# A change to a kernel

A Trainium2 kernel in raw Bass. Each change is traced through the code before it is run; then its result is given, and at the end why.

## The inputs

From the reference program:

~~~python
kernel_name = 'mk_hybrid_d1_jaxref_r8_07c625'
~~~

The reference program's inputs, by name, type and shape:

~~~text
L0_attn_a_x: float32 [16, 256, 128]
L0_attn_a_wq: float32 [128, 128]
L0_attn_a_wk: float32 [128, 128]
L0_attn_a_wv: float32 [128, 128]
L0_attn_b_w_q: float32 [16, 64, 128]
L0_attn_b_w_k: float32 [16, 64, 128]
L0_attn_b_w_v: float32 [16, 64, 128]
L0_attn_b_w_o: float32 [1024, 128]
L0_ffn_W1: float32 [8, 128, 512]
L0_ffn_b1: float32 [8, 512]
L0_ffn_W2: float32 [8, 512, 128]
L0_ffn_b2: float32 [8, 128]
L0_ffn_Wr: float32 [128, 8]
L0_ffn_br: float32 [8]
~~~

## The kernel

This version passes the check below. Parts that the changes do not touch are left out, as marked.

~~~python
from contextlib import ExitStack
import numpy as np
import concourse.bass as bass
from concourse import mybir
F32 = mybir.dt.float32
F32R = mybir.dt.float32r
BF16 = mybir.dt.bfloat16
I32 = mybir.dt.int32
ALU = mybir.AluOpType
ACT = mybir.ActivationFunctionType
AX = mybir.AxisListType
P = 128
NB, M, D = 16, 256, 128
TPB = M // P
NT = NB * TPB
H, DK = 16, 64
NPAIR = H // 2
E, F = 8, 512
FC = F // P
GROUPS = 2
GB = NB // GROUPS
GT = GB * TPB
NJ = GT + E - 1
NL = GROUPS * NJ
W1W = F + FC
W2W = FC * D + D
RING = 4
EPS = 1e-5
SCALE_A = float(1.0 / np.sqrt(np.float32(D)))
SCALE_B = float(1.0 / np.sqrt(np.float32(DK)))
MASKED, HIGHEST = -3.0e38, 3.4e38
YCHUNKS = ((0, 6), (6, 12), (12, 18), (18, NJ))
XCHUNKS = ((0, 4), (4, NJ))
C_ID, C_UP, C_ONE = 0, P, 2 * P
C_ZERO, C_MASK = 3 * P, 4 * P
C_E8 = 5 * P
C_SCAN = C_E8 + E
C_TILE = C_SCAN + E * GT
C_W = C_TILE + NJ * E
def one_pass(ap):
    return ap.bitcast(F32R)
def ds(i, n=1):
    return bass.ds(i, n)
def fixed(v):
    return isinstance(v, int)
def wait(eng, sem, value):
    if not fixed(value) or value > 0:
        eng.wait_ge(sem, value)
def turns(eng, body, first, last, n=2):
    assert first % n == 0 and last % n == 0
    with eng.Fori(first // n, last // n) as turn:
        for u in range(n):
            body(turn * n + u, u)
def peeled(body, first, last, n=2):
    for s in range(first, last):
        body(s, s % n)
def head_at(h):
    return h ^ 1
VT, VW = 8, M
def expert_steps(eng, step, first=0, beside=None):
    second, tail = NJ // RING * RING, NL // RING * RING
    peeled(step, first, 2 * RING, RING)
    turns(eng, step, 2 * RING, second, RING)
    peeled(step, second, second + RING, RING)
    turns(eng, step, second + RING, tail, RING)
    for s in range(tail, NL + 5):
        step(s, s % RING)
        if beside is not None and NL <= s < NL + 4:
            beside(s - NL)
def has(b, n=NB):
    return not fixed(b) or 0 <= b < n
def build(nc, x, wqk_a, wv_a, rope, w_q, w_k, wv_b, w_o, W1, b1t, W2, b2, Wr, br, cst, out):
    ctx = ExitStack()
    with ctx:
        def sb(name, shape, dt=F32):
            return ctx.enter_context(nc.sbuf_tensor(name, shape, dt))
        def sem(name):
            return ctx.enter_context(nc.semaphore(name))
        xs_dram = [nc.dram_tensor(f"xs_dram{g}", [P * NJ, D], F32, kind="Internal").ap() for g in range(GROUPS)]
        ys_dram = [nc.dram_tensor(f"ys_dram{g}", [P * NJ, D], F32, kind="Internal").ap() for g in range(GROUPS)]
        X = sb("X", [P, NT, D])
        CST = sb("CST", [P, C_W])
        ident = CST[:, C_ID:C_ID + P]
        upperb = sb("upperb", [P, P], BF16)
        onesb = sb("onesb", [P, P], BF16)
        half = sb("half", [P, TPB])
        WQK = sb("WQK", [P, 4, D])
        WVA = sb("WVA", [P, D])
        ROPE = sb("ROPE", [P, 2, 2 * M])
        QKh, QKl = (sb(n, [P, H, D]) for n in ("QKh", "QKl"))
        WVBh, WVBl = (sb(n, [P, H * DK]) for n in ("WVBh", "WVBl"))
        WO = sb("WO", [P, NPAIR, D])
        W1S = sb("W1S", [P, E, W1W])
        W2S = sb("W2S", [P, E, W2W])
        WRS = sb("WRS", [P, E])
        BRS = sb("BRS", [P, E])
        LN = {}
        for n in "AFB":
            LN[n] = {
                "stats": sb(f"stats{n}", [P, 2, TPB, 6]), "mv": sb(f"mv{n}", [P, 2, TPB, 2]),
                "var": sb(f"var{n}", [P, 2, TPB]), "rstd": sb(f"rstd{n}", [P, 2, TPB]),
                "out": LN["A"]["out"] if n == "B" else sb(f"ln{n}", [P, 2, TPB, D]),
                "s_stats": sem(f"ln{n}_stats"), "s_mv": sem(f"ln{n}_mv"), "s_var": sem(f"ln{n}_var"),
                "s_rstd": sem(f"ln{n}_rstd"), "s_out": sem(f"ln{n}_out"),
            }
        TOK = sb("TOK", [P, NT, D])
        XY = sb("XY", [P, NL, D])
        lent = XY[:, NJ:NL, :].rearrange("p j d -> p (j d)")
        xs1 = sb("xs1", [P, 2, D])
        w1b1 = sb("w1b1", [P, 2, W1W])
        xnT = sb("xnT", [P, 2, M])
        rot = w1b1[:, :, 0:2 * M]
        qks = lent[:, 4 * TPB * M:4 * TPB * M + 2 * M]
# ... lines 114 to 128 left out
        WQB = yT[0:DK, 0, :, :].rearrange("p a (c d) -> p (a c) d", c=2)
        WKB = yT[0:DK, 1, :, :].rearrange("p a (c d) -> p (a c) d", c=2)
        WVB = pb.rearrange("p a b -> p (a b)")[:, 0:H * DK]
        yflat = yT.rearrange("p a b m -> p (a b m)")
        w2b2 = yflat[:, 0:RING * W2W].rearrange("p (r w) -> p r w", r=RING)
        hT = yflat[:, RING * W2W:RING * W2W + 2 * F].rearrange("p (a c t) -> p a c t", a=2, c=FC)
        fT = sb("fT", [P, 2, M])
        LG = sb("LG", [P, NT, E])
        GATE = sb("GATE", [P, NT])
        POS = sb("POS", [P, NT], I32)
        TE = sb("TE", [P, NL], I32)
        r_mx = sb("r_mx", [P, GT])
        r_sh = sb("r_sh", [P, GT, E])
        r_ex = sb("r_ex", [P, GT, E])
        r_den = sb("r_den", [P, GT])
        r_eq = sb("r_eq", [P, GT, E])
# ... lines 145 to 161 left out
        PS = ctx.enter_context(nc.psum_tensor("PS", [P, 8, 512], F32))
        s_cst, s_x0, s_x1, s_wa, s_wb, s_wr, s_w1, s_w2, s_xs0 = (
            sem(n) for n in ("cst_in", "x_first_in", "x_rest_in", "w_attn_a_in", "w_attn_b_in", "w_router_in",
                             "w1_in", "w2_in", "xs_zeroed"))
        s_castb, s_zero = sem("consts_cast"), sem("zeros_set")
# ... lines 167 to 169 left out
             "out_ps", "x"))
        r_xT_ps, r_xT, r_tok, r_lg_ps, r_lg = (sem("r_" + n) for n in ("xT_ps", "xT", "tok", "lg_ps", "lg"))
        r_step, r_exp, r_pre_ps = (sem("r_" + n) for n in ("step", "exp", "pre_ps"))
        scattered = [sem(f"scattered{k}") for k in range(4)]
        gathered = [sem(f"gathered{k}") for k in range(4)]
        last_gathered = [sem(f"last_gathered{q}") for q in range(4)]
        xs_in = [[sem(f"xs_in{k}_{c}") for c in range(len(XCHUNKS))] for k in range(4)]
        ys_out = [sem(f"ys_out{k}") for k in range(4)]
        f_in, f_xT_ps, f_xT, f_w, f_h_ps, f_gelu, f_y_ps, f_y = (
            sem("f_" + n) for n in ("in", "xT_ps", "xT", "w", "h_ps", "gelu", "y_ps", "y"))
        b_qk_ps, b_qk, b_qkl, b_wv = (sem(n) for n in ("b_qk_ps", "b_qk", "b_qkl", "b_wv"))
        b_comb, b_xT_ps, b_xT, b_xl, b_v_ps, b_v, b_vl, b_out_ps, b_x = (
            sem("b_" + n) for n in ("comb", "xT_ps", "xT", "xl", "v_ps", "v", "vl", "out_ps", "x"))
        b_g_ps, b_g, b_gl, b_s_ps, b_nb, b_exp, b_rinv, b_p, b_pT_ps, b_pTh, b_pT, b_av, b_y = (
            sem("b_h" + n) for n in ("g_ps", "g", "gl", "s_ps", "nb", "exp", "rinv", "p", "pT_ps", "pTh", "pT", "av", "y"))
        dve_waited, pool_waited = sem("dve_waited"), sem("pool_waited")
        x_done, s_out = sem("x_done"), sem("out_stored")
        block = ctx.enter_context(nc.Block())
        @block.sync
        def _(sp):
            xv = x.rearrange("b (t p) d -> p (b t) d", p=P)
            sp.dma_start(CST[:, :], cst).then_inc(s_cst, 16)
            sp.dma_start(X[:, 0:4, :], xv[:, 0:4, :]).then_inc(s_x0, 16)
            sp.dma_start(WQK[:, :, :], wqk_a).then_inc(s_wa, 16)
            sp.dma_start(ROPE[:, :, :], rope).then_inc(s_wa, 16)
            sp.dma_start(WVA[:, :], wv_a).then_inc(s_wa, 16)
            sp.dma_start(WRS[:, :], Wr).then_inc(s_wr, 16)
            sp.dma_start(BRS[:, :], br.rearrange("(a e) -> a e", a=1).to_broadcast([P, E])).then_inc(s_wr, 16)
            sp.dma_start(X[:, 4:NT, :], xv[:, 4:NT, :]).then_inc(s_x1, 16)
            sp.wait_ge(s_zero, 1)
            for g in range(GROUPS):
                sp.dma_start(xs_dram[g].rearrange("(p j) d -> p j d", p=P), XY[:, 0:NJ, :]).then_inc(s_xs0, 16)
            sp.dma_start(W1S[:, :, 0:F], W1.rearrange("e d f -> d e f")).then_inc(s_w1, 16)
            sp.dma_start(W1S[:, :, F:W1W], b1t).then_inc(s_w1, 16)
            for c in range(FC):
                sp.dma_start(W2S[:, :, c * D:(c + 1) * D],
                             W2[:, c * P:(c + 1) * P, :].rearrange("e p d -> p e d")).then_inc(s_w2, 16)
            sp.dma_start(W2S[:, :, FC * D:W2W], b2.rearrange("(a e) d -> a e d", a=1).to_broadcast([P, E, D])
                         ).then_inc(s_w2, 16)
            sp.dma_start(WQB, w_q.rearrange("h k c -> k h c")).then_inc(s_wb, 16)
            sp.dma_start(WKB, w_k.rearrange("h k c -> k h c")).then_inc(s_wb, 16)
            sp.dma_start(WVB, wv_b).then_inc(s_wb, 16)
            sp.dma_start(WO[:, :, :], w_o.rearrange("(a p) d -> p a d", p=P)).then_inc(s_wb, 16)
            for k in range(4):
                g = k % GROUPS
                xsv = xs_dram[g].rearrange("(p j) d -> p j d", p=P)
                ysv = ys_dram[g].rearrange("(p j) d -> p j d", p=P)
                sp.wait_ge(scattered[k], 16 * GT)
                if k >= GROUPS:
                    sp.wait_ge(gathered[k - GROUPS], 16 * GT)
                for c, (j0, j1) in enumerate(XCHUNKS):
                    sp.dma_start(XY[:, g * NJ + j0:g * NJ + j1, :], xsv[:, j0:j1, :]).then_inc(xs_in[k][c], 16)
                if k % 2 == 1:
                    for kk in (k - 1, k):
                        gg = kk % GROUPS
                        yv = ys_dram[gg].rearrange("(p j) d -> p j d", p=P)
                        for j0, j1 in YCHUNKS:
                            sp.wait_ge(f_y, NJ * kk + j1)
                            sp.dma_start(yv[:, j0:j1, :], XY[:, gg * NJ + j0:gg * NJ + j1, :]).then_inc(ys_out[kk], 16)
            ov = out.rearrange("b (t p) d -> p (b t) d", p=P)
            for q in range(8):
                sp.wait_ge(x_done, q + 1)
                sp.dma_start(ov[:, 4 * q:4 * q + 4, :], X[:, 4 * q:4 * q + 4, :]).then_inc(s_out, 16)
            sp.wait_ge(s_out, 8 * 16)
        @block.gpsimd
        def _(pool):
            nc.gpsimd.memset(XY[:, 0:NJ, :], 0.0).then_inc(s_zero, 1)
            pool.wait_ge(s_castb, 1)
            def rstd(ln, n, slot):
                pool.wait_ge(ln["s_var"], n + 1)
                nc.gpsimd.tensor_tensor(ln["rstd"][:, slot, :], ln["var"][:, slot, :], half[:, :],
                                        ALU.pow).then_inc(ln["s_rstd"], 1)
            def scatter(k, t):
                tile = GT * (k % GROUPS) + t
                nc.gpsimd.indirect_dma_start(
                    out=xs_dram[k % GROUPS], out_offset=bass.IndirectOffsetOnAxis(ap=POS[:, tile:tile + 1], axis=0),
                    in_=TOK[:, tile, :], in_offset=None).then_inc(scattered[k], 16)
            def before_scatters(k):
                pool.wait_ge(r_step, STEPS * (k + 1))
                pool.wait_ge(r_tok, GB * (k + 1))
                if k < GROUPS:
                    pool.wait_ge(s_xs0, 32)
                else:
                    for c in range(len(XCHUNKS)):
                        pool.wait_ge(xs_in[k - GROUPS][c], 16)
            def gather(k, t):
                tile = GT * (k % GROUPS) + t
                nc.gpsimd.indirect_dma_start(
                    out=TOK[:, tile, :], out_offset=None, in_=ys_dram[k % GROUPS],
                    in_offset=bass.IndirectOffsetOnAxis(ap=POS[:, tile:tile + 1], axis=0)
                ).then_inc(gathered[k] if k < 3 else last_gathered[t // 4], 16)
            def attn_a(s, u):
                if has(s):
                    rstd(LN["A"], s, u)
                if has(s - 4):
                    rstd(LN["F"], s - 4, u)
                b = s - 1
                if has(b):
                    pool.wait_ge(a_qks, b + 1)
                    wait(pool, a_rope, b)
                    if fixed(b) and b == 0:
                        pool.wait_ge(s_wa, 48)
                    nc.gpsimd.tensor_tensor(rot[:, 1, :], qks[:, :], ROPE[:, 1, :], ALU.mult).then_inc(a_sin, 1)
            peeled(attn_a, 0, 8)
            turns(pool, attn_a, 8, 14)
# ... lines 275 to 277 left out
                    before_scatters(0)
                for t in range(3 * (s - 14), min(3 * (s - 13), GT)):
                    scatter(0, t)
            before_scatters(1)
            for t in range(GT):
                scatter(1, t)
            pool.wait_ge(ys_out[0], 16 * len(YCHUNKS))
            for t in range(GT):
                gather(0, t)
            def attn_b(s, u, more=None):
                hb, fb = s - 1, s - 2
                for h in range(H):
                    b, hh = (hb, h - 2) if h >= 2 else (fb, h - 2 + H)
                    if has(b):
                        pool.wait_ge(b_rinv, b * H + (hh + 1))
                        pool.sem_inc(pool_waited)
                        nc.gpsimd.tensor_scalar(pb[:, hh % 4, 0:P], pb[:, hh % 4, 0:P], rib[:, hh % 4, 0:1], 1.0,
                                                ALU.mult, ALU.mult)
                        nc.gpsimd.tensor_scalar(pb[:, hh % 4, P:3 * P], pb[:, hh % 4, P:3 * P], rib[:, hh % 4, 1:2],
                                                1.0, ALU.mult, ALU.mult).then_inc(b_p, 1)
                    if h == 12 and has(fb):
                        rstd(LN["F"], fb + NB, u)
                    if h == 6 and has(s):
                        rstd(LN["B"], s, u)
                    if more is not None:
                        more(h)
            def gather1(h):
                if h == 0:
                    pool.wait_ge(ys_out[1], 16 * len(YCHUNKS))
                gather(1, h)
            def scatter2(h):
                if h == 0:
                    before_scatters(2)
                scatter(2, h)
            attn_b(0, 0)
            attn_b(1, 1, gather1)
            peeled(attn_b, 2, 4)
            turns(pool, attn_b, 4, 10)
            attn_b(10, 0)
            attn_b(11, 1, scatter2)
            turns(pool, attn_b, 12, 16)
            peeled(attn_b, 16, 18)
            before_scatters(3)
            for t in range(GT):
                scatter(3, t)
            for k in (2, 3):
                pool.wait_ge(ys_out[k], 16 * len(YCHUNKS))
                for t in range(GT):
                    gather(k, t)
        @block.scalar
        def _(act):
            def router_copies(n, tile, slot, bank):
                act.wait_ge(LN["F"]["s_out"], n + 1)
                nc.scalar.copy(TOK[:, ds(tile, TPB), :], LN["F"]["out"][:, slot, :, :]).then_inc(r_tok, 1)
                act.wait_ge(r_xT_ps, n + 1)
                wait(act, r_lg_ps, n - 1)
                nc.scalar.copy(fT[:, slot, :], PS[:, bank, 0:M]).then_inc(r_xT, 1)
            def attn_a(s, u):
                v = (u + 1) % 2
                b = s - 1
                if has(b):
                    act.wait_ge(a_xT_ps, b + 1)
                    wait(act, a_v_ps, b - 1)
                    nc.scalar.copy(xnT[:, v, :], PS[:, 4, 0:M]).then_inc(a_xT, 1)
                b = s - 5
                if has(b):
                    router_copies(b, TPB * b, v, 7)
                b = s - 3
                if has(b):
                    act.wait_ge(a_pT_ps, b + 1)
                    wait(act, a_out_ps, b - 1)
                    nc.scalar.copy(pTa[:, v, :, :], PS[:, 3, :].rearrange("p (t m) -> p t m", t=TPB)).then_inc(a_pT, 1)
                b = s - 1
                if has(b):
                    act.wait_ge(a_qk_ps, b + 1)
                    wait(act, a_sin, b)
                    nc.scalar.copy(qks[:, :], PS[:, 1, :]).then_inc(a_qks, 1)
                b = s - 2
                if has(b):
                    act.wait_ge(a_nb, b + 1)
                    wait(act, a_pT_ps, b - 1)
                    wait(act, a_rinv, b - 1)
                    for i in range(TPB):
                        last = nc.scalar.activation(pa[:, u, i, :], PS[:, 2, i * M:(i + 1) * M], ACT.Exp,
                                                    bias=nba[:, u, i:i + 1], scale=SCALE_A,
                                                    accum_out=rsa[:, u, i:i + 1])
                    last.then_inc(a_exp, 1)
                b = s - 1
                if has(b):
                    act.wait_ge(a_v_ps, b + 1)
                    wait(act, a_out_ps, b - 1)
                    nc.scalar.copy(va[:, v, :, :], PS[:, 5, 0:TPB * D].rearrange("p (t d) -> p t d", t=TPB)).then_inc(a_v, 1)
            def route(k):
                act.wait_ge(r_step, STEPS * k + SHIFT_STEP)
                nc.scalar.activation(r_ex[:, :, :], r_sh[:, :, :], ACT.Exp).then_inc(r_exp, 1)
            def experts(layer):
                n0 = NL * layer
                def ring(j):
                    return n0 if fixed(j) and j < 2 else n0 + (j - 1)
                def step(s, u):
                    w, v = u % 2, (u + 1) % 2
                    j = s - 2
                    if has(j, NL):
                        act.wait_ge(f_xT_ps, n0 + (j + 1))
                        wait(act, f_h_ps, ring(j))
                        nc.scalar.copy(xsT[:, w, :], PS[:, 2 + w, 0:P]).then_inc(f_xT, 1)
                    j = s - 3
                    if has(j, NL):
                        act.wait_ge(f_h_ps, n0 + (j + 1))
                        wait(act, f_y_ps, ring(j))
                        for c in range(FC):
                            last = nc.scalar.activation(hT[:, v, c, :], PS[:, v, c * P:(c + 1) * P], ACT.Gelu,
                                                        bias=w1b1[:, v, F + c:F + c + 1])
                        last.then_inc(f_gelu, 1)
                route(GROUPS * layer + 1)
                expert_steps(act, step, 0, first_quarter if layer == 0 else None)
            def first_quarter(i):
                attn_b(0, 0, 4 * i, 4 * i + 4)
            def qk_parts(q):
                act.wait_ge(b_qk_ps, q + 1)
                nc.scalar.copy(one_pass(QKh[:, 4 * q:4 * q + 4, :]),
                               PS[:, q % 2, :].rearrange("p (h d) -> p h d", h=4)).then_inc(b_qk, 1)
            def attn_b(s, u, h0=0, h1=H):
                hb, fb, v = s - 1, s - 2, (u + 1) % 2
                for h in range(h0, h1):
                    if h % 2 == 0:
                        b, hh = (hb, h - 5) if h >= 5 else (fb, h - 5 + H)
                        if has(b):
                            pair = hh // 2
                            act.wait_ge(b_av, b * H + (hh + 1))
                            if pair == 0:
                                wait(act, b_out_ps, b - 1)
                            nc.scalar.copy(yT[:, v if b is hb else u, pair, :],
                                                  PS[:, 7, 0:M]).then_inc(b_y, 1)
                    if has(hb):
                        cnt = hb * H + h
                        act.wait_ge(b_g_ps, cnt + 1)
                        wait(act, b_s_ps, cnt - 1)
                        nc.scalar.copy(one_pass(gh[:, h % 2, :]), PS[:, 4 + h % 2, P:M])
                        nc.scalar.copy(g0[:, h % 2, :], PS[:, 4 + h % 2, 0:P]).then_inc(b_g, 1)
                        if h < VT:
                            act.wait_ge(b_v_ps, hb * VT + (h + 1))
                            if h == 0:
                                wait(act, b_av, (hb - 1) * H)
                            to = (one_pass(vh[:, v, :]), v1[:, v, :])[h % 2]
                            nc.scalar.copy(to[:, h // 2 * VW:(h // 2 + 1) * VW], PS[:, 4 + h % 2, M:2 * M]
                                           ).then_inc(b_v, 1)
                    if h == 12 and has(s):
                        act.wait_ge(b_xT_ps, s + 1)
                        wait(act, b_s_ps, (s - 1) * H)
                        nc.scalar.copy(one_pass(xh[:, u, :]), PS[:, 4, M:2 * M])
                        nc.scalar.copy(xnT[:, u, :], PS[:, 4, M:2 * M]).then_inc(b_xT, 1)
                    b, hh = (hb, h - 3) if h >= 3 else (fb, h - 3 + H)
                    if has(b):
                        cnt = b * H + hh
                        act.wait_ge(b_pT_ps, cnt + 1)
                        wait(act, b_av, cnt - 1)
                        nc.scalar.copy(one_pass(pTh[:, hh % 2, :]), PS[:, 2 + hh % 2, 0:M]).then_inc(b_pTh, 1)
                    b, hh = (hb, h - 1) if h >= 1 else (fb, H - 1)
                    if has(b):
                        cnt = b * H + hh
                        act.wait_ge(b_nb, cnt + 1)
                        wait(act, b_pT_ps, cnt - 3)
                        wait(act, b_rinv, cnt - 3)
                        r = hh % 4
                        nc.scalar.activation(pb[:, r, 0:P], PS[:, hh % 2, 0:P], ACT.Exp, bias=nbb[:, r, 0:1],
                                             scale=-1.0, accum_out=rsb[:, r, 0:1])
                        nc.scalar.activation(pb[:, r, P:3 * P], PS[:, hh % 2, P:3 * P], ACT.Exp, bias=nbb[:, r, 1:2],
                                             scale=-1.0, accum_out=rsb[:, r, 1:2]).then_inc(b_exp, 1)
                    if h == 14 and has(fb):
                        router_copies(fb + NB, TPB * fb, u, 6)
# ... lines 449 to 453 left out
                attn_a(s, s % 2)
                if s >= NB + 1:
                    qk_parts(s - (NB + 1))
            act.wait_ge(s_wb, 64)
            nc.scalar.copy(one_pass(WVBh[:, :]), WVB).then_inc(b_wv, 1)
            experts(0)
            act.wait_ge(ys_out[1], 16 * len(YCHUNKS))
            peeled(attn_b, 1, 4)
            turns(act, attn_b, 4, 10)
            route(2)
            turns(act, attn_b, 10, 16)
            peeled(attn_b, 16, 18)
            experts(1)
        @block.vector
        def _(dve):
# ... lines 469 to 471 left out
            nc.vector.memset(half[:, :], -0.5).then_inc(s_castb, 1)
            def bn_stats(ln, n, tile, slot):
                dve.sem_inc(dve_waited)
                for i in range(TPB):
                    last = nc.vector.bn_stats(ln["stats"][:, slot, i, :], X[:, ds(tile + i), :])
                last.then_inc(ln["s_stats"], 1)
            def bn_aggr(ln, n, slot):
                dve.wait_ge(ln["s_stats"], n + 1)
                dve.sem_inc(dve_waited)
                for i in range(TPB):
                    last = nc.vector.bn_aggr(ln["mv"][:, slot, i, :], ln["stats"][:, slot, i, :])
                last.then_inc(ln["s_mv"], 1)
            def norm_var(ln, n, slot):
                dve.wait_ge(ln["s_mv"], n + 1)
                nc.vector.tensor_scalar(ln["var"][:, slot, :], ln["mv"][:, slot, :, 1], EPS, None,
                                        ALU.add).then_inc(ln["s_var"], 1)
            def norm_stats(ln, n, tile, slot):
                bn_stats(ln, n, tile, slot)
                bn_aggr(ln, n, slot)
                norm_var(ln, n, slot)
            def norm_apply(ln, n, tile, slot):
                dve.wait_ge(ln["s_rstd"], n + 1)
                for i in range(TPB):
                    last = nc.vector.tensor_scalar(ln["out"][:, slot, i, :], X[:, ds(tile + i), :],
                                                   ln["mv"][:, slot, i, 0:1], ln["rstd"][:, slot, i:i + 1],
                                                   ALU.subtract, ALU.mult)
                last.then_inc(ln["s_out"], 1)
            def logits(n, tile, bank):
                dve.wait_ge(r_lg_ps, n + 1)
                nc.vector.tensor_tensor(LG[:, ds(tile, TPB), :],
                                        PS[:, bank, M:M + TPB * E].rearrange("p (t e) -> p t e", t=TPB),
                                        BRS[:, None, :].to_broadcast([P, TPB, E]), ALU.add).then_inc(r_lg, 1)
            def attn_a(s, u):
                v = (u + 1) % 2
# ... lines 506 to 522 left out
                if has(b):
                    dve.wait_ge(a_x, b + 1)
                    wait(dve, r_tok, b - 1)
                    norm_stats(LN["F"], b, TPB * b, u)
                b = s - 3
# ... lines 528 to 543 left out
                if has(b):
# ... lines 545 to 548 left out
                    dve.wait_ge(a_max, b + 1)
                    nc.vector.tensor_scalar(nba[:, u, :], mxa[:, u, :], -SCALE_A, None, ALU.mult).then_inc(a_nb, 1)
                b = s - 1
                if has(b):
# ... lines 553 to 558 left out
                if has(b):
                    if fixed(b) and b == 0:
                        dve.wait_ge(s_wr, 32)
                    logits(b, TPB * b, 7)
            def route(k, between=None):
                g = k % GROUPS
                t0 = g * GT
                lg = LG[:, t0:t0 + GT, :]
                done = [STEPS * k]
                def then(ins):
                    done[0] += 1
                    ins.then_inc(r_step, 1)
                    if between is not None and done[0] % PACE == 0:
                        n = done[0] % STEPS // PACE
                        between((n if n else PACED) - 1)
                    dve.wait_ge(r_step, done[0])
                def over_e(ap):
                    return ap.unsqueeze(2).to_broadcast([P, GT, E])
                dve.wait_ge(r_lg, GB * (k + 1))
                then(nc.vector.reduce_max(r_mx[:, :], lg, AX.X))
                then(nc.vector.tensor_tensor(r_sh[:, :, :], lg, over_e(r_mx[:, :]), ALU.subtract))
# ... lines 580 to 624 left out
            def experts(layer):
                n0 = NL * layer
                def ring(j):
                    return n0 if fixed(j) and j < 2 else n0 + (j - 1)
                def step(s, u):
                    v, w, r = (u + 1) % 2, u % 2, u % RING
                    if has(s - 2, NL):
                        e = dve.value_load(TE[0:1, ds(s - 2)], min_val=0, max_val=E - 1)
                    j = s - 5
                    if has(j, NL):
                        n = n0 + j
                        dve.wait_ge(f_y_ps, n + 1)
                        nc.vector.tensor_tensor(XY[:, ds(j), :], PS[:, 6 + v, 0:D],
                                                w2b2[:, (u - 5) % RING, FC * D:W2W], ALU.add).then_inc(f_y, 1)
                    j = s - 2
                    if has(j, NL):
                        n = n0 + j
                        if fixed(j) and j == 0 and layer == 0:
                            dve.wait_ge(s_w1, 32)
                            dve.wait_ge(s_w2, 16 * (FC + 1))
                            dve.wait_ge(b_qk_ps, 4)
                        wait(dve, f_h_ps, ring(j))
                        wait(dve, f_gelu, ring(j))
                        nc.vector.tensor_copy(w1b1[:, w, :], W1S[:, ds(e), :])
                        wait(dve, f_y, n0 if fixed(j) and j < RING else n0 + (j - (RING - 1)))
                        nc.vector.tensor_copy(w2b2[:, (u - 2) % RING, :], W2S[:, ds(e), :]).then_inc(f_w, 1)
                    j = s
                    if has(j, NL):
                        for kk in range(GROUPS):
                            for c, (j0, _) in enumerate(XCHUNKS):
                                if fixed(j) and j == (kk * NJ if kk else j0):
                                    dve.wait_ge(xs_in[GROUPS * layer + kk][c], 16)
                        wait(dve, f_xT_ps, ring(j))
                        nc.vector.tensor_copy(xs1[:, w, :], XY[:, ds(j), :]).then_inc(f_in, 1)
                route(GROUPS * layer + 1, lambda i: step(i, i % RING))
                expert_steps(dve, step, PACED, first_quarter if layer == 0 else None)
            def first_quarter(i):
                attn_b(0, 0, 4 * i, 4 * i + 4)
            def qk_parts(q):
                dve.wait_ge(b_qk, q + 1)
                nc.vector.tensor_tensor(one_pass(QKl[:, 4 * q:4 * q + 4, :]),
                                        PS[:, q % 2, :].rearrange("p (h d) -> p h d", h=4),
                                        QKh[:, 4 * q:4 * q + 4, :], ALU.subtract).then_inc(b_qkl, 1)
            def combine(tile, s_inc):
                for i in range(TPB):
                    last = nc.vector.scalar_tensor_tensor(
                        out=X[:, ds(tile + i), :], in0=TOK[:, ds(tile + i), :], scalar=GATE[:, ds(tile + i)],
                        in1=X[:, ds(tile + i), :], op0=ALU.mult, op1=ALU.add)
                if s_inc is not None:
                    last.then_inc(s_inc, 1)
            def attn_b(s, u, h0=0, h1=H):
                hb, fb, v = s - 1, s - 2, (u + 1) % 2
                for h in range(h0, h1):
# ... lines 678 to 714 left out
                    if h == 9 and has(fb):
                        dve.wait_ge(b_out_ps, fb + 1)
                        nc.vector.tensor_tensor(X[:, ds(TPB * fb, TPB), :],
                                                PS[:, 6, 0:TPB * D].rearrange("p (t d) -> p t d", t=TPB),
                                                X[:, ds(TPB * fb, TPB), :], ALU.add).then_inc(b_x, 1)
                    if h == 10 and has(fb):
                        dve.wait_ge(b_x, fb + 1)
                        dve.wait_ge(r_tok, fb + (NB - 1))
                        bn_stats(LN["F"], fb + NB, TPB * fb, u)
                    if h == 11 and has(fb):
# ... lines 725 to 727 left out
                    if h == 13 and has(fb):
                        norm_apply(LN["F"], fb + NB, TPB * fb, u)
                    if h == 15 and has(fb):
                        logits(fb + NB, TPB * fb, 6)
                    if h == 3 and has(s):
                        if fixed(s) and s in (0, GB):
                            dve.wait_ge(gathered[s // GB], 16 * GT)
                        combine(TPB * s, b_comb)
                    if h == 4 and has(s):
                        dve.wait_ge(b_comb, s + 1)
                        wait(dve, b_xT_ps, s - 1)
                        bn_stats(LN["B"], s, TPB * s, u)
                    if h == 5 and has(s):
# ... lines 741 to 754 left out
                attn_a(s, s % 2)
                if s >= NB + 1:
                    qk_parts(s - (NB + 1))
            experts(0)
            dve.wait_ge(b_wv, 1)
            nc.vector.tensor_tensor(one_pass(WVBl[:, :]), WVB, WVBh[:, :], ALU.subtract).then_inc(b_qkl, 1)
            dve.wait_ge(ys_out[1], 16 * len(YCHUNKS))
            peeled(attn_b, 1, 4)
            turns(dve, attn_b, 4, 8)
            peeled(attn_b, 8, 10)
            route(2)
            turns(dve, attn_b, 10, 16)
            peeled(attn_b, 16, 18)
            experts(1)
            dve.wait_ge(gathered[2], 16 * GT)
            for q in range(8):
                if q >= 4:
                    dve.wait_ge(last_gathered[q - 4], 64)
                for b in range(2):
                    combine(4 * q + TPB * b, x_done if b == 1 else None)
        @block.tensor
        def _(pe):
            mm, tr = nc.tensor.matmul, nc.tensor.transpose
            def split(ps, lhs, rhs):
                mm(ps, one_pass(lhs[0]), one_pass(rhs[0]), start=True, stop=False)
                mm(ps, one_pass(lhs[0]), one_pass(rhs[1]), start=False, stop=False)
                return mm(ps, one_pass(lhs[1]), one_pass(rhs[0]), start=False, stop=True)
            def router_T(n, slot, bank):
                pe.wait_ge(LN["F"]["s_out"], n + 1)
                for i in range(TPB):
                    last = tr(PS[:, bank, i * P:(i + 1) * P], LN["F"]["out"][:, slot, i, :], ident)
                last.then_inc(r_xT_ps, 1)
            def router(n, slot, bank):
                pe.wait_ge(r_xT, n + 1)
                for i in range(TPB):
                    last = mm(PS[:, bank, M + i * E:M + (i + 1) * E], fT[:, slot, i * P:(i + 1) * P], WRS[:, :],
                              start=True, stop=True)
                last.then_inc(r_lg_ps, 1)
            def attn_a(s, u):
                v = (u + 1) % 2
                b = s - 1
                if has(b):
                    pe.wait_ge(LN["A"]["s_out"], b + 1)
                    wait(pe, a_xT, b)
                    for i in range(TPB):
# ... lines 800 to 856 left out
            def route(k):
                bank = ROUTE_BANKS[k]
                pe.wait_ge(r_step, STEPS * k + HOT_STEP)
                if k == 2:
                    pe.wait_ge(r_lg, GB * (k + 1))
                hot = r_hot[:, :, :].rearrange("p e t -> p (e t)")
                mm(PS[:, bank, 0:E * GT], upperb[:, :], hot, start=True, stop=True)
                mm(PS[:, bank, E * GT:2 * E * GT], onesb[:, :], hot, start=True, stop=True).then_inc(r_pre_ps, 1)
                if k % GROUPS == 0:
                    pe.wait_ge(r_step, STEPS * k + READ_STEP)
            def experts(layer):
                n0 = NL * layer
                def ring(j):
                    return n0 if fixed(j) and j < 2 else n0 + (j - 1)
                def step(s, u):
                    v, w, r = (u + 1) % 2, u % 2, u % RING
                    j = s - 1
                    if has(j, NL):
                        n = n0 + j
                        pe.wait_ge(f_in, n + 1)
                        wait(pe, f_xT, ring(j))
                        tr(PS[:, 2 + v, 0:P], xs1[:, v, :], ident).then_inc(f_xT_ps, 1)
                    j = s - 3
                    if has(j, NL):
                        n = n0 + j
                        pe.wait_ge(f_xT, n + 1)
                        pe.wait_ge(f_w, n + 1)
                        wait(pe, f_gelu, ring(j))
                        for c in range(FC):
                            last = mm(PS[:, v, c * P:(c + 1) * P], w1b1[:, v, c * P:(c + 1) * P], xsT[:, v, :],
                                      start=True, stop=True)
                        last.then_inc(f_h_ps, 1)
                    j = s - 4
                    if has(j, NL):
                        n = n0 + j
                        pe.wait_ge(f_gelu, n + 1)
                        wait(pe, f_y, ring(j))
                        for c in range(FC):
                            last = mm(PS[:, 6 + w, 0:D], hT[:, w, c, :], w2b2[:, r, c * D:(c + 1) * D],
                                      start=c == 0, stop=c == FC - 1)
                        last.then_inc(f_y_ps, 1)
                route(GROUPS * layer + 1)
                expert_steps(pe, step, 0, first_quarter if layer == 0 else None)
            def first_quarter(i):
                attn_b(0, 0, 4 * i, 4 * i + 4)
# ... lines 902 to 911 left out
            def attn_b(s, u, h0=0, h1=H):
                hb, fb, v = s - 1, s - 2, (u + 1) % 2
                def scores(b, hh, slot):
                    cnt = b * H + hh
                    pe.wait_ge(b_g, cnt + 1)
# ... lines 917 to 922 left out
                def transposes(b, hh):
                    cnt = b * H + hh
                    pe.wait_ge(b_p, cnt + 1)
                    wait(pe, b_pT, cnt - 1)
                    for c in range(3):
                        last = tr(PS[:, 2 + hh % 2, c * P:(c + 1) * P], pb[:, hh % 4, c * P:(c + 1) * P], ident)
                    last.then_inc(b_pT_ps, 1)
                def product(b, hh, slot):
                    cnt = b * H + hh
                    pe.wait_ge(b_pT, cnt + 1)
# ... lines 933 to 945 left out
                for h in range(h0, h1):
# ... lines 947 to 964 left out
                    if h == 12 and has(s):
                        pe.wait_ge(LN["B"]["s_out"], s + 1)
                        for i in range(TPB):
                            last = tr(PS[:, 4, M + i * P:M + (i + 1) * P], LN["B"]["out"][:, u, i, :], ident)
# ... lines 969 to 1011 left out
            experts(0)
            pe.wait_ge(f_y, 2 * NJ)
            pe.wait_ge(b_qkl, 5)
            peeled(attn_b, 1, 4)
# ... lines 1016 to 1020 left out
STEPS, SHIFT_STEP, HOT_STEP, READ_STEP = 28, 2, 6, 9
ROUTE_BANKS = (7, 5, 6, 5)
PACE = 4
PACED = STEPS // PACE
_OUT = (NB, M, D)
def tables():
    i = np.arange(D // 2, dtype=np.float32)
    theta = np.power(np.float32(10000.0), (np.float32(-2.0) * (i - np.float32(1.0)) / np.float32(D)).astype(np.float32))
    ang = (np.arange(M, dtype=np.float32)[:, None] * theta[None, :].astype(np.float32)).astype(np.float32)
    cos, sin = np.cos(ang).T, np.sin(ang).T
    rope = np.zeros((P, 2, 2, M), np.float32)
    rope[0::2, 0], rope[1::2, 0] = cos[:, None, :], cos[:, None, :]
    rope[0::2, 1], rope[1::2, 1] = sin[:, None, :], -sin[:, None, :]
    cst = np.zeros((P, C_W), np.float32)
    r = np.arange(P)
    cst[:, C_ID:C_ID + P] = np.eye(P)
    cst[:, C_UP:C_UP + P] = r[:, None] < r[None, :]
    cst[:, C_ONE:C_ONE + P] = 1.0
    cst[:, C_ZERO:C_ZERO + P] = 0.0
    cst[:, C_MASK:C_MASK + P] = np.where(r[:, None] < r[None, :], MASKED, 0.0)
    cst[:, C_E8:C_E8 + E] = E - np.arange(E)
    cst[:, C_SCAN:C_SCAN + E * GT] = (np.arange(E * GT) % GT != 0)
    cst[:, C_TILE:C_TILE + NJ * E] = np.arange(NJ * E) // E
    return rope.reshape(P, 2, 2 * M), cst
def kernel(**inputs):
    import concourse.bacc as _bacc
    from concourse.bass_utils import run_bass_kernel_spmd as _run
    a = {n.replace("L0_", ""): np.asarray(v) for n, v in inputs.items()}
    swap = np.arange(D) ^ 1
    wq, wk = a["attn_a_wq"].T, a["attn_a_wk"].T
    rope, cst = tables()
    arrays = {
        "x": a["attn_a_x"],
        "wqk_a": np.stack([wq, wq[:, swap], wk, wk[:, swap]], axis=1),
        "wv_a": a["attn_a_wv"].T,
        "rope": rope,
        "w_q": a["attn_b_w_q"],
        "w_k": a["attn_b_w_k"],
        "wv_b": a["attn_b_w_v"].reshape(H * DK, D).T,
# ... lines 1060 to 1070 left out
    args = [nc.dram_tensor(n, v.shape, mybir.dt.from_np(v.dtype), kind="ExternalInput").ap()
            for n, v in arrays.items()]
    out = nc.dram_tensor("out_dram", _OUT, F32, kind="ExternalOutput").ap()
# ... lines 1074 to 1077 left out
~~~

## The check

Each version is built for the chip and then run in the instruction-level simulator with its race detector on. The run must end, and the outputs must be finite and agree with the reference within bounds. A version can fail by a data race, a semaphore race, a deadlock, NaN or inf, wrong values, a read of memory that it has not written, or a refusal by the build. The simulator fills memory that was never written with NaN and refuses most reads of bytes that still belong to an earlier tile. The race detector takes semaphore waits and drains, with what follows from them, as order. Queue order serves between TensorE's matmuls and transposes, except in the row-tile case below; on another engine it does not order a compute instruction's write after an earlier compute instruction's read, whatever the distance. It also counts as data races, when nothing orders them, two engines on one PSUM bank and 32-partition quadrant, reads included; two matmuls from different row tiles of one tiling mode into one bank and quadrant; and two Pool instructions in which different Q7 cores both read or both write the same 16 partitions, the cores being counted from each operand's start partition. A wait on an engine's compute instruction covers its earlier compute instructions. Most reads of SBUF or PSUM bytes last written under another tensor's name are refused, padding included.

## Change 1, to the kernel above

~~~diff
--- before.py
+++ after.py
@@ -22,6 +22,8 @@
 GT = GB * TPB
 NJ = GT + E - 1
 NL = GROUPS * NJ
+DI = D + 1
+NONE = GT * P
 W1W = F + FC
 W2W = FC * D + D
 RING = 4
@@ -29,7 +31,7 @@
 SCALE_A = float(1.0 / np.sqrt(np.float32(D)))
 SCALE_B = float(1.0 / np.sqrt(np.float32(DK)))
 MASKED, HIGHEST = -3.0e38, 3.4e38
-YCHUNKS = ((0, 6), (6, 12), (12, 18), (18, NJ))
+LENT = 20
 XCHUNKS = ((0, 4), (4, NJ))
 C_ID, C_UP, C_ONE = 0, P, 2 * P
 C_ZERO, C_MASK = 3 * P, 4 * P
@@ -69,15 +71,15 @@
             beside(s - NL)
 def has(b, n=NB):
     return not fixed(b) or 0 <= b < n
-def build(nc, x, wqk_a, wv_a, rope, w_q, w_k, wv_b, w_o, W1, b1t, W2, b2, Wr, br, cst, out):
+def build(nc, ids, x, wqk_a, wv_a, rope, w_q, w_k, wv_b, w_o, W1, b1t, W2, b2, Wr, br, cst, out):
     ctx = ExitStack()
     with ctx:
         def sb(name, shape, dt=F32):
             return ctx.enter_context(nc.sbuf_tensor(name, shape, dt))
         def sem(name):
             return ctx.enter_context(nc.semaphore(name))
-        xs_dram = [nc.dram_tensor(f"xs_dram{g}", [P * NJ, D], F32, kind="Internal").ap() for g in range(GROUPS)]
-        ys_dram = [nc.dram_tensor(f"ys_dram{g}", [P * NJ, D], F32, kind="Internal").ap() for g in range(GROUPS)]
+        xs_dram = [nc.dram_tensor(f"xs_dram{k}", [P * NJ, DI], F32, kind="Internal").ap() for k in range(4)]
+        yt_dram = [nc.dram_tensor(f"yt_dram{k}", [NONE + 1, D], F32, kind="Internal").ap() for k in range(4)]
         X = sb("X", [P, NT, D])
         CST = sb("CST", [P, C_W])
         ident = CST[:, C_ID:C_ID + P]
@@ -103,8 +105,8 @@
                 "s_stats": sem(f"ln{n}_stats"), "s_mv": sem(f"ln{n}_mv"), "s_var": sem(f"ln{n}_var"),
                 "s_rstd": sem(f"ln{n}_rstd"), "s_out": sem(f"ln{n}_out"),
             }
-        TOK = sb("TOK", [P, NT, D])
-        XY = sb("XY", [P, NL, D])
+        TOK = sb("TOK", [P, NT, DI])
+        XY = sb("XY", [P, NL, DI])
         lent = XY[:, NJ:NL, :].rearrange("p j d -> p (j d)")
         xs1 = sb("xs1", [P, 2, D])
         w1b1 = sb("w1b1", [P, 2, W1W])
@@ -135,6 +137,7 @@
         fT = sb("fT", [P, 2, M])
         LG = sb("LG", [P, NT, E])
         GATE = sb("GATE", [P, NT])
+        IDS = sb("IDS", [P, NT + NJ], I32)
         POS = sb("POS", [P, NT], I32)
         TE = sb("TE", [P, NL], I32)
         r_mx = sb("r_mx", [P, GT])
@@ -173,8 +176,9 @@
         scattered = [sem(f"scattered{k}") for k in range(4)]
         gathered = [sem(f"gathered{k}") for k in range(4)]
         last_gathered = [sem(f"last_gathered{q}") for q in range(4)]
+        s_ids = sem("numbers_in")
         xs_in = [[sem(f"xs_in{k}_{c}") for c in range(len(XCHUNKS))] for k in range(4)]
-        ys_out = [sem(f"ys_out{k}") for k in range(4)]
+        returned, lent_returned = [sem(f"returned{k}") for k in range(4)], sem("lent_returned")
         f_in, f_xT_ps, f_xT, f_w, f_h_ps, f_gelu, f_y_ps, f_y = (
             sem("f_" + n) for n in ("in", "xT_ps", "xT", "w", "h_ps", "gelu", "y_ps", "y"))
         b_qk_ps, b_qk, b_qkl, b_wv = (sem(n) for n in ("b_qk_ps", "b_qk", "b_qkl", "b_wv"))
@@ -189,6 +193,7 @@
         def _(sp):
             xv = x.rearrange("b (t p) d -> p (b t) d", p=P)
             sp.dma_start(CST[:, :], cst).then_inc(s_cst, 16)
+            sp.dma_start(IDS[:, :], ids).then_inc(s_ids, 16)
             sp.dma_start(X[:, 0:4, :], xv[:, 0:4, :]).then_inc(s_x0, 16)
             sp.dma_start(WQK[:, :, :], wqk_a).then_inc(s_wa, 16)
             sp.dma_start(ROPE[:, :, :], rope).then_inc(s_wa, 16)
@@ -196,9 +201,9 @@
             sp.dma_start(WRS[:, :], Wr).then_inc(s_wr, 16)
             sp.dma_start(BRS[:, :], br.rearrange("(a e) -> a e", a=1).to_broadcast([P, E])).then_inc(s_wr, 16)
             sp.dma_start(X[:, 4:NT, :], xv[:, 4:NT, :]).then_inc(s_x1, 16)
-            sp.wait_ge(s_zero, 1)
-            for g in range(GROUPS):
-                sp.dma_start(xs_dram[g].rearrange("(p j) d -> p j d", p=P), XY[:, 0:NJ, :]).then_inc(s_xs0, 16)
+            sp.wait_ge(s_zero, 3)
+            for k in range(4):
+                sp.dma_start(xs_dram[k].rearrange("(p j) d -> p j d", p=P), XY[:, 0:NJ, :]).then_inc(s_xs0, 16)
             sp.dma_start(W1S[:, :, 0:F], W1.rearrange("e d f -> d e f")).then_inc(s_w1, 16)
             sp.dma_start(W1S[:, :, F:W1W], b1t).then_inc(s_w1, 16)
             for c in range(FC):
@@ -212,20 +217,21 @@
             sp.dma_start(WO[:, :, :], w_o.rearrange("(a p) d -> p a d", p=P)).then_inc(s_wb, 16)
             for k in range(4):
                 g = k % GROUPS
-                xsv = xs_dram[g].rearrange("(p j) d -> p j d", p=P)
-                ysv = ys_dram[g].rearrange("(p j) d -> p j d", p=P)
+                xsv = xs_dram[k].rearrange("(p j) d -> p j d", p=P)
                 sp.wait_ge(scattered[k], 16 * GT)
-                if k >= GROUPS:
-                    sp.wait_ge(gathered[k - GROUPS], 16 * GT)
                 for c, (j0, j1) in enumerate(XCHUNKS):
                     sp.dma_start(XY[:, g * NJ + j0:g * NJ + j1, :], xsv[:, j0:j1, :]).then_inc(xs_in[k][c], 16)
                 if k % 2 == 1:
                     for kk in (k - 1, k):
-                        gg = kk % GROUPS
-                        yv = ys_dram[gg].rearrange("(p j) d -> p j d", p=P)
-                        for j0, j1 in YCHUNKS:
-                            sp.wait_ge(f_y, NJ * kk + j1)
-                            sp.dma_start(yv[:, j0:j1, :], XY[:, gg * NJ + j0:gg * NJ + j1, :]).then_inc(ys_out[kk], 16)
+                        sp.wait_ge(returned[kk], 16 * (NJ - LENT if kk == 1 else NJ))
+                        if kk == 1:
+                            sp.wait_ge(lent_returned, 16 * LENT)
+                        ytv = yt_dram[kk][0:NONE, :].rearrange("(t p) d -> p t d", p=P)
+                        t0 = GT * (kk % GROUPS)
+                        for q in range(4) if kk == 3 else (0,):
+                            a, b = (4 * q, 4 * q + 4) if kk == 3 else (0, GT)
+                            sp.dma_start(TOK[:, t0 + a:t0 + b, 0:D], ytv[:, a:b, :]).then_inc(
+                                last_gathered[q] if kk == 3 else gathered[kk], 16)
             ov = out.rearrange("b (t p) d -> p (b t) d", p=P)
             for q in range(8):
                 sp.wait_ge(x_done, q + 1)
@@ -233,7 +239,10 @@
             sp.wait_ge(s_out, 8 * 16)
         @block.gpsimd
         def _(pool):
-            nc.gpsimd.memset(XY[:, 0:NJ, :], 0.0).then_inc(s_zero, 1)
+            nc.gpsimd.memset(XY[:, 0:NJ, 0:D], 0.0).then_inc(s_zero, 1)
+            pool.wait_ge(s_ids, 16)
+            nc.gpsimd.tensor_copy(XY[:, 0:NJ, D].bitcast(I32), IDS[:, NT:NT + NJ]).then_inc(s_zero, 1)
+            nc.gpsimd.tensor_copy(TOK[:, :, D].bitcast(I32), IDS[:, 0:NT]).then_inc(s_zero, 1)
             pool.wait_ge(s_castb, 1)
             def rstd(ln, n, slot):
                 pool.wait_ge(ln["s_var"], n + 1)
@@ -242,22 +251,21 @@
             def scatter(k, t):
                 tile = GT * (k % GROUPS) + t
                 nc.gpsimd.indirect_dma_start(
-                    out=xs_dram[k % GROUPS], out_offset=bass.IndirectOffsetOnAxis(ap=POS[:, tile:tile + 1], axis=0),
+                    out=xs_dram[k], out_offset=bass.IndirectOffsetOnAxis(ap=POS[:, tile:tile + 1], axis=0),
                     in_=TOK[:, tile, :], in_offset=None).then_inc(scattered[k], 16)
             def before_scatters(k):
                 pool.wait_ge(r_step, STEPS * (k + 1))
                 pool.wait_ge(r_tok, GB * (k + 1))
-                if k < GROUPS:
-                    pool.wait_ge(s_xs0, 32)
-                else:
-                    for c in range(len(XCHUNKS)):
-                        pool.wait_ge(xs_in[k - GROUPS][c], 16)
-            def gather(k, t):
-                tile = GT * (k % GROUPS) + t
-                nc.gpsimd.indirect_dma_start(
-                    out=TOK[:, tile, :], out_offset=None, in_=ys_dram[k % GROUPS],
-                    in_offset=bass.IndirectOffsetOnAxis(ap=POS[:, tile:tile + 1], axis=0)
-                ).then_inc(gathered[k] if k < 3 else last_gathered[t // 4], 16)
+                pool.wait_ge(s_xs0, 64)
+            def give_back(k):
+                for j in range(NJ):
+                    tile = NJ * (k % GROUPS) + j
+                    pool.wait_ge(f_y, NJ * k + j + 1)
+                    nc.gpsimd.indirect_dma_start(
+                        out=yt_dram[k],
+                        out_offset=bass.IndirectOffsetOnAxis(ap=XY[:, tile, D:DI].bitcast(I32), axis=0),
+                        in_=XY[:, tile, 0:D], in_offset=None).then_inc(
+                            lent_returned if k == 1 and j < LENT else returned[k], 16)
             def attn_a(s, u):
                 if has(s):
                     rstd(LN["A"], s, u)
@@ -281,9 +289,8 @@
             before_scatters(1)
             for t in range(GT):
                 scatter(1, t)
-            pool.wait_ge(ys_out[0], 16 * len(YCHUNKS))
-            for t in range(GT):
-                gather(0, t)
+            give_back(0)
+            give_back(1)
             def attn_b(s, u, more=None):
                 hb, fb = s - 1, s - 2
                 for h in range(H):
@@ -301,17 +308,12 @@
                         rstd(LN["B"], s, u)
                     if more is not None:
                         more(h)
-            def gather1(h):
-                if h == 0:
-                    pool.wait_ge(ys_out[1], 16 * len(YCHUNKS))
-                gather(1, h)
             def scatter2(h):
                 if h == 0:
                     before_scatters(2)
                 scatter(2, h)
             attn_b(0, 0)
-            attn_b(1, 1, gather1)
-            peeled(attn_b, 2, 4)
+            peeled(attn_b, 1, 4)
             turns(pool, attn_b, 4, 10)
             attn_b(10, 0)
             attn_b(11, 1, scatter2)
@@ -320,15 +322,13 @@
             before_scatters(3)
             for t in range(GT):
                 scatter(3, t)
-            for k in (2, 3):
-                pool.wait_ge(ys_out[k], 16 * len(YCHUNKS))
-                for t in range(GT):
-                    gather(k, t)
+            give_back(2)
+            give_back(3)
         @block.scalar
         def _(act):
             def router_copies(n, tile, slot, bank):
                 act.wait_ge(LN["F"]["s_out"], n + 1)
-                nc.scalar.copy(TOK[:, ds(tile, TPB), :], LN["F"]["out"][:, slot, :, :]).then_inc(r_tok, 1)
+                nc.scalar.copy(TOK[:, ds(tile, TPB), 0:D], LN["F"]["out"][:, slot, :, :]).then_inc(r_tok, 1)
                 act.wait_ge(r_xT_ps, n + 1)
                 wait(act, r_lg_ps, n - 1)
                 nc.scalar.copy(fT[:, slot, :], PS[:, bank, 0:M]).then_inc(r_xT, 1)
@@ -457,7 +457,7 @@
             act.wait_ge(s_wb, 64)
             nc.scalar.copy(one_pass(WVBh[:, :]), WVB).then_inc(b_wv, 1)
             experts(0)
-            act.wait_ge(ys_out[1], 16 * len(YCHUNKS))
+            act.wait_ge(lent_returned, 16 * LENT)
             peeled(attn_b, 1, 4)
             turns(act, attn_b, 4, 10)
             route(2)
@@ -634,7 +634,7 @@
                     if has(j, NL):
                         n = n0 + j
                         dve.wait_ge(f_y_ps, n + 1)
-                        nc.vector.tensor_tensor(XY[:, ds(j), :], PS[:, 6 + v, 0:D],
+                        nc.vector.tensor_tensor(XY[:, ds(j), 0:D], PS[:, 6 + v, 0:D],
                                                 w2b2[:, (u - 5) % RING, FC * D:W2W], ALU.add).then_inc(f_y, 1)
                     j = s - 2
                     if has(j, NL):
@@ -655,7 +655,7 @@
                                 if fixed(j) and j == (kk * NJ if kk else j0):
                                     dve.wait_ge(xs_in[GROUPS * layer + kk][c], 16)
                         wait(dve, f_xT_ps, ring(j))
-                        nc.vector.tensor_copy(xs1[:, w, :], XY[:, ds(j), :]).then_inc(f_in, 1)
+                        nc.vector.tensor_copy(xs1[:, w, :], XY[:, ds(j), 0:D]).then_inc(f_in, 1)
                 route(GROUPS * layer + 1, lambda i: step(i, i % RING))
                 expert_steps(dve, step, PACED, first_quarter if layer == 0 else None)
             def first_quarter(i):
@@ -668,7 +668,7 @@
             def combine(tile, s_inc):
                 for i in range(TPB):
                     last = nc.vector.scalar_tensor_tensor(
-                        out=X[:, ds(tile + i), :], in0=TOK[:, ds(tile + i), :], scalar=GATE[:, ds(tile + i)],
+                        out=X[:, ds(tile + i), :], in0=TOK[:, ds(tile + i), 0:D], scalar=GATE[:, ds(tile + i)],
                         in1=X[:, ds(tile + i), :], op0=ALU.mult, op1=ALU.add)
                 if s_inc is not None:
                     last.then_inc(s_inc, 1)
@@ -731,7 +731,7 @@
                         logits(fb + NB, TPB * fb, 6)
                     if h == 3 and has(s):
                         if fixed(s) and s in (0, GB):
-                            dve.wait_ge(gathered[s // GB], 16 * GT)
+                            dve.wait_ge(gathered[s // GB], 16)
                         combine(TPB * s, b_comb)
                     if h == 4 and has(s):
                         dve.wait_ge(b_comb, s + 1)
@@ -758,7 +758,7 @@
             experts(0)
             dve.wait_ge(b_wv, 1)
             nc.vector.tensor_tensor(one_pass(WVBl[:, :]), WVB, WVBh[:, :], ALU.subtract).then_inc(b_qkl, 1)
-            dve.wait_ge(ys_out[1], 16 * len(YCHUNKS))
+            dve.wait_ge(lent_returned, 16 * LENT)
             peeled(attn_b, 1, 4)
             turns(dve, attn_b, 4, 8)
             peeled(attn_b, 8, 10)
@@ -766,10 +766,10 @@
             turns(dve, attn_b, 10, 16)
             peeled(attn_b, 16, 18)
             experts(1)
-            dve.wait_ge(gathered[2], 16 * GT)
+            dve.wait_ge(gathered[2], 16)
             for q in range(8):
                 if q >= 4:
-                    dve.wait_ge(last_gathered[q - 4], 64)
+                    dve.wait_ge(last_gathered[q - 4], 16)
                 for b in range(2):
                     combine(4 * q + TPB * b, x_done if b == 1 else None)
         @block.tensor
@@ -1049,7 +1049,10 @@
     swap = np.arange(D) ^ 1
     wq, wk = a["attn_a_wq"].T, a["attn_a_wk"].T
     rope, cst = tables()
+    ids = np.full((P, NT + NJ), NONE, np.int32)
+    ids[:, 0:NT] = (np.arange(NT) % GT * P)[None, :] + np.arange(P)[:, None]
     arrays = {
+        "ids": ids,
         "x": a["attn_a_x"],
         "wqk_a": np.stack([wq, wq[:, swap], wk, wk[:, swap]], axis=1),
         "wv_a": a["attn_a_wv"].T,
~~~

### Trace

1. Hunks in order.
- Constants: `DI = 129`, `NONE = 2048`, `LENT = 20` added; `YCHUNKS` removed. GT = 16, NJ = 23, NL = 46.
- `build` gains `ids`; `xs_dram` becomes four [2944, 129] buffers; `ys_dram` becomes four `yt_dram` [2049, 128].
- `TOK`, `XY` get rows of 129; `lent` grows with them; `IDS` [128, 55] I32 is new.
- Semaphores: `s_ids`, `returned`, `lent_returned` are new; `ys_out` goes.
- SP: loads `IDS`, waits `s_zero` 3, zeroes four buffers, drops the chunked store, loads `TOK` back plainly from `yt_dram`.
- Pool: memset of columns 0:D, two id copies; `give_back` replaces the gathers; `give_back(0)` and `give_back(1)` stand before `attn_b(0, 0)`, and 2 and 3 stand at the end.
- ACT and DVE: slices 0:D; waits on `lent_returned` 320, `gathered` 16, `last_gathered` 16.
- Host: `ids` array.

2. Initial ids. Are the id columns written before any scatter reads them? Pool waits `s_ids` 16, copies ids to `XY[:, 0:NJ, D]` and `TOK[:, :, D]`, and each copy increments `s_zero`. SP's `sp.wait_ge(s_zero, 3)` needs all three Pool instructions, so the four zero DMAs read a complete XY. Scatters wait `pool.wait_ge(s_xs0, 64)`, that is 4 DMAs x 16, which also carries the TOK copy through SP. The values are at most 2048, exact in an fp32 datapath, and the bitcasts keep 4 bytes. Both operands are in SBUF, legal for Pool. That wait of 64 closes it.

3. Scatter and load. Rows carry 129 elements on both sides: `TOK[:, tile, :]` to `xs_dram[k]`, then to `XY[:, g*NJ+j, :]`. With one DRAM buffer per k, the old waits on `gathered[k-2]` and `xs_in[k-2]` protected reuse that no longer happens in DRAM. Reuse of XY remains: load k = 2 overwrites tiles 0 to 22, read by `give_back(0)`. SP passed `returned[0]` 368 and, for kk = 1, `returned[1]` 48 with `lent_returned` 320, in its k = 1 turn, before issuing k = 2. Counts: `give_back(1)` sends j = 0..19 to `lent_returned` (20 x 16) and j = 20..22 to `returned[1]` (3 x 16). They match.

4. Return into TOK. SP writes `TOK[:, t0+a:t0+b, 0:D]`. The scatter sources were read before `scattered[k]` reached 256, which SP waited for. Every token id 0..2047 of a group appears once, so rows 0..2047 of `yt_dram` are all written before the load; row 2048 is not loaded. `gathered[k]` gets one increment of 16, and the waits are now 16; for k = 3 each `last_gathered[q]` also gets one. These agree.

5. Row `NONE`. Padding rows carry 2048: 2944 - 2048 = 896 of them per k. Several `give_back` DMAs therefore write row 2048, with nothing waiting between them, and one DMA names it repeatedly. The Trainium skill's DMA page says a repeated scatter index leaves one writer's data, and that DMAs are not ordered by sharing an engine. The row is never read, so values are safe. Whether the detector follows the actual indirect rows is not shown by the printed lines; the suspicion of a DRAM race stays open as a possible fault.

6. Lent region. 20 tiles x 129 = 2580 elements, and `qks` ends at 2048 + 512 = 2560. The other users of `lent` stand in left-out lines, so whether LENT covers them all is not settled here.

7. Pool's new place in the program. Before, Pool waited only for `ys_out[0]` before `attn_b(0, 0)`, which needed `f_y` up to 23. Now it runs `give_back(1)` first. Its last trip, j = 22, waits `f_y >= NJ*1 + 22 + 1 = 46`. Does anything that produces the 46th `f_y` need Pool's `attn_b(0, 0)`?

8. DVE is the only producer of `f_y`: in `step(s)`, j = s - 5. The 46th increment is j = 45, at s = 50. `expert_steps`: tail = 46 // 4 * 4 = 44, so the last loop covers s = 44..50, with `beside(s - NL)` at s = 46, 47, 48, 49. Layer 0 passes `first_quarter`, so DVE runs `attn_b(0, 0, 0, 4)` after step 46, (4, 8) after 47, (8, 12) after 48, (12, 16) after 49. Step 50 comes only after all sixteen h of `attn_b(0, 0)`.
By trips: after step 46, f_y = 42; after 47, 43; after 48, 44; after 49, 45; after 50, 46.

9. What does DVE wait for inside `attn_b(0, 0)`? At h = 3 it waits `gathered[0]` 16. That needs `returned[0]` 368, for which Pool needs f_y 23, long passed; this closes. At h = 4 it does `bn_stats(LN["B"], 0, ...)`, and at h = 5 a branch for `has(s)` follows, partly left out. PE's own `attn_b(0, 0)` at h = 12 waits `LN["B"]["s_out"] >= 1`, so DVE's normalisation of batch 0 belongs to this same phase. `norm_apply` begins with `dve.wait_ge(ln["s_rstd"], n + 1)`.
The exact h of the LN B call is in left-out lines 741 to 754. The printed consumer at PE h = 12, and the next phase's use of `xh` by hb = 0, place it in `attn_b(s)` after h = 5.

10. Who increments LN B's `s_rstd`? Only Pool's `rstd`, called as `if h == 6 and has(s): rstd(LN["B"], s, u)`. For s = 0 that is in `attn_b(0, 0)`, which follows `give_back(1)` in Pool's in-order stream. Pool is then held at `f_y >= 45` or 46, at the latest at 46.

11. The cycle: DVE stands at LN B `s_rstd >= 1` with f_y at most 45, step 50 unissued. Pool stands in `give_back(1)`, with `rstd(LN["B"], 0)` behind it. Could another engine break it? PE's h = 12 wait needs DVE's `s_out`; ACT's h = 12 wait `b_xT_ps >= 1` needs PE; SP waits `lent_returned` and `returned[1]` from Pool. PE's last expert output, j = 45 at s = 49, is issued before its beside call, so `f_y_ps` is available, but DVE never reaches it. Nothing outside the cycle increments either semaphore.

12. Remaining places, briefly. `lent_returned` 320 and the `2 * NJ` wait on PE lie after the stuck point. The SBUF growth is 46 x 4 + 32 x 4 + 55 x 4 = 532 bytes plus padding, small.

13. Weighing. Step 11 occurs on every schedule, given DVE's normalisation of batch 0 in its own phase. Step 5's race on row 2048 is possible but depends on unseen detector behaviour; it would be reached earlier in the run, and ranks below the certain fault. The forecast is that Pool waits for one of the last expert tiles while DVE, before that tile, waits for Pool's reciprocal square root: a hang.

Verdict before the run: it deadlocks (chance of passing: 5 in 100).

### Result

The version failed with a data race.

~~~text
RaceCondition: Single-core race (core 0)
WRITE(yt_dram0) without proper synchronization with prior op WRITE(yt_dram0) that updates returned0 to 48, but this WRITE only waited on returned0 >= 0. Both are SDMA packets (numbered per (queue, engine) ring, over the whole run, in the order their producers registered them): prior is packets on SWDGE queue 0 (qPoolDynamic) engines 7,8,9,10,11,12,13,14,15 (#34 on engine 0); current is packets on SWDGE queue 0 (qPoolDynamic) engines 8,9,10,11,12,13,14,15 (#36 on engine 0): the two DMAs spray these bytes over their engines differently (or the simulator does not know which engine moves which byt [cut]
Prior Instruction I-341 :  PL DMACopy out=[dt.float32@yt_dram0_set:[[128, 2049], [1, 128]]] in=[dt.float32@XY_set+258:[[5934, 128], [1, 128]], dt.int32@XY_set+386:[[5934, 128], [1, 1]], R[Pool_last_index_339]] queue=qPoolDynamic mode=Copy oob_is_err=True cce_op=AluOpType.bypass single_packet=False ant_dge_precooked=False  update:S[returned0]+=16
Current Instruction I-349 :  PL DMACopy out=[dt.float32@yt_dram0_set:[[128, 2049], [1, 128]]] in=[dt.float32@XY_set+516:[[5934, 128], [1, 128]], dt.int32@XY_set+644:[[5934, 128], [1, 1]], R[Pool_last_index_347]] queue=qPoolDynamic mode=Copy oob_is_err=True cce_op=AluOpType.bypass single_packet=False ant_dge_precooked=False  update:S[returned0]+=16
~~~

## Trying a fix

Step 5: trips j = 2 (`XY` offset 258, I-341, `returned0` to 48) and j = 4 (offset 516, I-349) both write row `NONE` of `yt_dram0` unordered. Each padding slot needs its own row. Steps 7 to 11 separately require Pool's `attn_b(0, 0)` before `f_y` 46.

~~~diff
--- before.py
+++ after.py
@@ -80,5 +80,5 @@
             return ctx.enter_context(nc.semaphore(name))
         xs_dram = [nc.dram_tensor(f"xs_dram{k}", [P * NJ, DI], F32, kind="Internal").ap() for k in range(4)]
-        yt_dram = [nc.dram_tensor(f"yt_dram{k}", [NONE + 1, D], F32, kind="Internal").ap() for k in range(4)]
+        yt_dram = [nc.dram_tensor(f"yt_dram{k}", [NONE + P * NJ, D], F32, kind="Internal").ap() for k in range(4)]
         X = sb("X", [P, NT, D])
         CST = sb("CST", [P, C_W])
@@ -258,6 +258,6 @@
                 pool.wait_ge(r_tok, GB * (k + 1))
                 pool.wait_ge(s_xs0, 64)
-            def give_back(k):
-                for j in range(NJ):
+            def give_back(k, j0=0, j1=NJ):
+                for j in range(j0, j1):
                     tile = NJ * (k % GROUPS) + j
                     pool.wait_ge(f_y, NJ * k + j + 1)
@@ -291,5 +291,5 @@
                 scatter(1, t)
             give_back(0)
-            give_back(1)
+            give_back(1, 0, LENT)
             def attn_b(s, u, more=None):
                 hb, fb = s - 1, s - 2
@@ -314,4 +314,5 @@
                 scatter(2, h)
             attn_b(0, 0)
+            give_back(1, LENT, NJ)
             peeled(attn_b, 1, 4)
             turns(pool, attn_b, 4, 10)
@@ -1051,4 +1052,5 @@
     rope, cst = tables()
     ids = np.full((P, NT + NJ), NONE, np.int32)
+    ids[:, NT:] += np.arange(P * NJ, dtype=np.int32).reshape(P, NJ)
     ids[:, 0:NT] = (np.arange(NT) % GT * P)[None, :] + np.arange(P)[:, None]
     arrays = {
~~~

Padding ids become distinct, 2048 to 4991, exact in fp32 and inside 4992 rows, so no two writes meet. Pool's first 20 trips need `f_y` 43, which DVE reaches at step 47, before its h = 4 to 7; `rstd` then precedes the last three trips, opening the hidden cycle. Semaphore totals stay. The left-out users of `lent` past element 2580, and the larger rows' fit in SBUF, remain the main risks. Chance of passing: 74 in 100.

The patched version passed the check.

The run confirms that the two mends together pass; the patched version was not run on a chip. Separate rows cure the race. Neither hunk was tested alone, so the hang is not proven by a run. The patch gives up 2943 more rows in each `yt_dram` buffer and holds the last three trips of `give_back(1)` behind `attn_b(0, 0)`. No other printed place needs the mend.

## Why change 1 failed

The deciding rule is on the DMA page of the Trainium skill: the completion semaphore orders one DMA's write after another's, and sharing a queue or engine is not a substitute. Pool waits on `f_y` between the scatters, never on `returned`.

Before the change the results left through plain stores of disjoint chunks, and the gathers only read `ys_dram`, so no row was written twice within one `k`. The stores for `k = 2` and `k = 3` reused the two buffers, but only after `sp.wait_ge(gathered[k - GROUPS], 16 * GT)`.

A chip would get an arbitrary row 2048, which `yt_dram[kk][0:NONE, :]` never reads. For this race only the checker objects.

The trace in hindsight. Step 5 found the place: "Several `give_back` DMAs therefore write row 2048, with nothing waiting between them". It then left the race open on whether the detector follows the actual rows. That doubt could not save the version: rows followed or whole buffer assumed, row 2048 is written twice without order, and the check fails any data race, with no exemption for DRAM or for bytes that nobody reads.

Step 13 called it "possible". The 896 padding slots, at 128 per tile, fill at least seven of the 23 tiles, which makes it certain for any routing. The same step admits that it "would be reached earlier in the run", so ranking the hang first was wrong. `give_back(0)` needs only `f_y` 1 to 23, while the hang needs the end of `give_back(1)`.

The hang of steps 7 to 11 was not run. Its argument rests on printed waits, apart from the position of the LN B call that step 9 infers. Step 10's "held at `f_y >= 45` or 46" does not follow from the printed lines: if that call stands at h = 5 to 7, DVE stops after step 47 with `f_y` at 43, and Pool is held at 44. The cycle is the same. The patched version does not have this cycle, since Pool calls `attn_b(0, 0)` before it waits for an `f_y` above 43.

To carry over. When an indirect scatter sends padding slots to one dummy row, count how many separate DMAs must hit that row; without a completion wait or an explicit drain on Pool between them it is a reported DRAM race even if nobody reads the row, and it precedes a hang placed later in the program.
